# A change to a kernel

A Trainium2 kernel in raw Bass. Each change is traced through the code before it is run; then its result is given, and at the end why.

## The inputs

From the reference program:

~~~python
kernel_name = 'mk_sandwich_d1_jaxref_r2_dba93c'
_drawn_inputs = setup_inputs
def setup_inputs(seed: int=0):
    np.random.seed(seed)
    _w = jnp.asarray
    def _L0_attn_setup():
        import math
        import jax, jax.numpy as jnp
        import numpy as np
        B, S, D, H = (2, 1024, 512, 16)
        HD = D // H
        key = jax.random.key(seed)
        k1, k2, k3 = jax.random.split(key, 3)
        h = jax.random.normal(k1, (B, S, D), dtype=jnp.float32)
        Wqvk = jax.random.normal(k2, (D, 3 * D), dtype=jnp.float32) * (1.0 / math.sqrt(D))
        Wo = jax.random.normal(k3, (D, D), dtype=jnp.float32) * (1.0 / math.sqrt(D))
        return {'h': h, 'Wqvk': Wqvk, 'Wo': Wo}
    _L0_attn_in = _L0_attn_setup()
    def _L0_ffn_setup():
        import jax, jax.numpy as jnp
        import numpy as np
        B, S, D_MODEL, D_FF = (4, 1024, 512, 2048)
        def _quantum_transform(hidden, theta, w_real, w_imag):
            imag = w_imag * jnp.sin(theta + hidden * 0.1)
            quantum_phase = jnp.cos(theta) * w_real + jnp.sin(theta) * w_imag
            return hidden + quantum_phase * imag * 0.1
        key = jax.random.key(seed)
        ks = jax.random.split(key, 8)
        return {'x': jax.random.normal(ks[0], (B, S, D_MODEL), dtype=jnp.float32), 'W1': jax.random.normal(ks[1], (D_MODEL, D_FF), dtype=jnp.float32) * (1.0 / np.sqrt(D_MODEL)), 'b1': jnp.zeros((D_FF,), dtype=jnp.float32), 'quantum_phases': jax.random.normal(ks[2], (D_FF,), dtype=jnp.float32) * (2.0 * np.pi), 'quantum_weights_real': jax.random.normal(ks[3], (D_FF,), dtype=jnp.float32) * 0.1, 'quantum_weights_imag': jax.random.normal(ks[4], (D_FF,), dtype=jnp.float32) * 0.1, 'W2': jax.random.normal(ks[5], (D_FF, D_MODEL), dtype=jnp.float32) * (1.0 / np.sqrt(D_FF)), 'b2': jnp.zeros((D_MODEL,), dtype=jnp.float32)}
    _L0_ffn_in = _L0_ffn_setup()
    _d = {'L0_attn_h': _L0_attn_in['h'], 'L0_attn_Wqvk': _L0_attn_in['Wqvk'], 'L0_attn_Wo': _L0_attn_in['Wo'], 'L0_ffn_W1': _L0_ffn_in['W1'], 'L0_ffn_b1': _L0_ffn_in['b1'], 'L0_ffn_quantum_phases': _L0_ffn_in['quantum_phases'], 'L0_ffn_quantum_weights_real': _L0_ffn_in['quantum_weights_real'], 'L0_ffn_quantum_weights_imag': _L0_ffn_in['quantum_weights_imag'], 'L0_ffn_W2': _L0_ffn_in['W2'], 'L0_ffn_b2': _L0_ffn_in['b2']}
    _x0 = _d['L0_attn_h']
    _d['L0_attn_h'] = jax.random.normal(jax.random.fold_in(jax.random.key(seed), 1), (8, 1024, 512), dtype=_x0.dtype)
    del _x0
    return _d
def setup_inputs(seed=0):
    import zlib
    import numpy as np
    out = dict(_drawn_inputs(seed))
    spreads = {'L0_ffn_b1': (0.0, 0.1), 'L0_ffn_b2': (0.0, 0.1)}
    factors = {'L0_ffn_quantum_phases': 8.0,
     'L0_ffn_quantum_weights_real': 39.4,
     'L0_ffn_quantum_weights_imag': 8.0}
    for name, (base, spread) in spreads.items():
        noise = np.random.default_rng([zlib.crc32(name.encode()), seed]).standard_normal(out[name].shape)
        drawn = base * np.exp(spread * noise) if base else spread * noise
        out[name] = jnp.asarray(drawn.astype(out[name].dtype))
    for name, factor in factors.items():
        out[name] = (out[name] * factor).astype(out[name].dtype)
    return out
~~~

## The kernel

This version passes the check below. Parts that the changes do not touch are left out, as marked.

~~~python
import math
from contextlib import ExitStack
import concourse.bass as bass
from concourse import mybir
F32 = mybir.dt.float32
F32R = mybir.dt.float32r
BF16 = mybir.dt.bfloat16
F16 = mybir.dt.float16
I32 = mybir.dt.int32
ALU = mybir.AluOpType
ACT = mybir.ActivationFunctionType
AX_X = mybir.AxisListType.X
P = 128
BATCH, SEQ, D = 8, 1024, 512
HEADS, HD = 16, 32
FF = 2048
CH = 512
TPC = CH // P
KT = D // P
# ... lines 20 to 23 left out
EPS = 1e-5
# ... lines 25 to 31 left out
def split_weights(block, loads, raw, sem_loaded, sem_hi, sem_lo, after_loads=None, before_loads=None,
# ... lines 33 to 35 left out
    def _(sp):
        if before_loads:
            before_loads(sp)
        for n, (src, _at) in enumerate(loads):
            if n >= R:
                sp.wait_ge(sem_lo, n - R + 1)
            sp.dma_start(raw[n % R], src).then_inc(sem_loaded[n % R], 16)
        if after_loads:
            after_loads(sp)
    @block.scalar
    def _(act):
        for n, (_src, at) in enumerate(loads):
            act.wait_ge(sem_loaded[n % R], 16 * (n // R + 1))
            act.activation(at(0), raw[n % R], ACT.Copy).then_inc(sem_hi, 1)
        if last_scalar:
            last_scalar(act)
    @block.vector
    def _(dve):
        if first_vector:
            first_vector(dve)
        for n, (_src, at) in enumerate(loads):
            dve.wait_ge(sem_hi, n + 1)
            dve.tensor_tensor(at(1), raw[n % R], at(0).bitcast(F32), ALU.subtract).then_inc(sem_lo, 1)
def identity_matrix(pool, tile, sem):
    pool.memset(tile, 0.0).then_inc(sem, 1)
    pool.wait_ge(sem, 1)
    pool.affine_select(out=tile, in_=tile, compare_op=ALU.not_equal, fill=1.0, base=0,
                       pattern=[[-1, P]], channel_multiplier=1).then_inc(sem, 1)
def qkv_phase(nc, x, w_qvk, qk_parts, v_parts):
# ... lines 65 to 71 left out
    with ctx:
        def sb(name, shape, dt=F32):
            return ctx.enter_context(nc.sbuf_tensor(name, shape, dt))
        def sem(name):
            return ctx.enter_context(nc.semaphore("q_" + name))
        w = sb("q_w", [P, 2, KT, 3 * D], F32R)
        raw = sb("q_raw", [P, KT, 3 * D])
        xin = sb("q_x", [P, 2, TPC, D])
# ... lines 80 to 85 left out
        half = sb("q_half", [P, TPC])
        eps = sb("q_eps", [P, TPC])
        ident = sb("q_ident", [P, P])
# ... lines 89 to 92 left out
        pt = ctx.enter_context(nc.psum_tensor("q_pt", [P, 2, CH], F32))
        pm = ctx.enter_context(nc.psum_tensor("q_pm", [P, BANKS, CH], F32))
        w_loaded = [sem(f"w_loaded{n}") for n in range(KT)]
        w_hi, w_lo = sem("w_hi"), sem("w_lo")
        ident_set, half_set = sem("ident_set"), sem("half_set")
        x_loaded = [sem(f"x_loaded{e}") for e in range(2)]
        stats_done, mv_done, normed = sem("stats_done"), sem("mv_done"), sem("normed")
        ve_done, rstd_done = sem("ve_done"), sem("rstd_done")
        tr_done, tr_hi, tr_lo = sem("tr_done"), sem("tr_hi"), sem("tr_lo")
# ... lines 102 to 106 left out
        with nc.Block() as wblock:
# ... lines 108 to 114 left out
            def _(pool):
                identity_matrix(pool, ident[:, :], ident_set)
                pool.memset(half[:, :], -0.5).then_inc(half_set, 1)
                pool.memset(eps[:, :], EPS).then_inc(half_set, 1)
                pool.memset(zeros[:, :, :], 0.0).then_inc(half_set, 1)
                pool.memset(vstage[:, :, :, 0, HD:VF], 1.0).then_inc(half_set, 1)
                pool.memset(vstage[:, :, :, 1:VP, HD:VF], 0.0).then_inc(half_set, 1)
        with nc.Block() as block:
            @block.sync
            def _(sp):
                def load(n, e):
                    sp.dma_start(xin[:, e], x_v[n]).then_inc(x_loaded[e], 16)
                def store(i, e):
                    n = 2 * i + e
                    for m in range(QK):
                        sp.wait_ge(qk_lo, QK * n + m + 1 + QK)
                        sp.dma_start(qk_parts[i, m].rearrange("l p t -> p l t")[:, :, e * CH:(e + 1) * CH],
                                     stage[:, m % STAGE].bitcast(F32)).then_inc(stored[m % STAGE], 16)
                    sp.wait_ge(v_out, TPC * n + TPC + TPC)
                    sp.dma_start(v_parts[i].rearrange("(c t p) f -> c p t f", p=P, t=TPC)[e],
                                 vstage[:, :, :, :, :].rearrange("p t h a f -> p t (h a f)")).then_inc(v_stored, 16)
                for s in (*stored, v_stored):
                    sp.sem_inc(s, START)
                with sp.Fori(0, BATCH - 1) as i:
                    for e in range(2):
                        sp.wait_ge(tr_done, KT * (2 * i + e) + KT)
                        load(2 * i + e + 2, e)
                        store(i, e)
                for e in range(2):
                    store(BATCH - 1, e)
                for s in stored:
                    sp.wait_ge(s, 16 * (QK // STAGE) * NCH + START)
                sp.wait_ge(v_stored, 16 * NCH + START)
            @block.gpsimd
            def _(pool):
                def rstd_of(n, e):
                    pool.wait_ge(mv_done, n + 1)
                    pool.tensor_tensor(ve[:, e], mv[:, e, :, 1], eps[:, :], ALU.add).then_inc(ve_done, 1)
                    pool.wait_ge(ve_done, n + 1)
                    pool.tensor_tensor(rstd[:, e], ve[:, e], half[:, :], ALU.pow).then_inc(rstd_done, 1)
                def v_low_parts(n):
                    for t in range(TPC):
                        m = TPC * n + t
                        pool.wait_ge(v_rest, m + 1 + TPC)
                        pool.tensor_tensor(vstage[:, t, :, 1, 0:HD], vrest[:, t % 2], zeros[:, :, :], ALU.add
                                           ).then_inc(v_second, 1)
                        pool.wait_ge(v_second, m + 1)
                        pool.tensor_tensor(vstage[:, t, :, 2, 0:HD], vrest[:, t % 2], vstage[:, t, :, 1, 0:HD],
                                           ALU.subtract).then_inc(v_out, 1)
                rstd_of(0, 0)
                with pool.Fori(0, BATCH - 1) as i:
                    for e in range(2):
                        rstd_of(2 * i + e + 1, 1 - e)
                        v_low_parts(2 * i + e)
                rstd_of(NCH - 1, 1)
                for n in (NCH - 2, NCH - 1):
                    v_low_parts(n)
            @block.vector
            def _(dve):
                dve.sem_inc(qk_lo, QK)
                dve.sem_inc(v_rest, TPC)
                def ln_stats(n, e, turn):
                    dve.wait_ge(x_loaded[e], 16 * turn)
# ... lines 178 to 191 left out
                def transposed_lo(n, e, k):
                    dve.wait_ge(tr_hi, KT * n + k + 1)
                    dve.tensor_tensor(xT[:, e, 1, k, :], pt[:, k % 2, :], xT[:, e, 0, k, :].bitcast(F32),
                                      ALU.subtract).then_inc(tr_lo, 1)
                def chunk(i, e, last):
# ... lines 197 to 199 left out
                    for kind, m in SCHED:
# ... lines 201 to 203 left out
                        elif m < QK:
                            dve.wait_ge(qk_hi, QK * n + m + 1)
                            dve.tensor_tensor(stage[:, m % STAGE, 1], pm[:, m % BANKS, :],
                                              stage[:, m % STAGE, 0].bitcast(F32), ALU.subtract).then_inc(qk_lo, 1)
                        else:
# ... lines 209 to 211 left out
                            dve.tensor_tensor(vrest[:, t % 2], pm[:, m % BANKS, :].rearrange("p (h f) -> p h f", f=HD),
                                              vstage[:, t, :, 0, 0:HD], ALU.subtract).then_inc(v_rest, 1)
# ... lines 214 to 225 left out
            def _(act):
                act.sem_inc(v_out, TPC)
                def transposed_hi(n, e, k):
                    act.wait_ge(tr_done, KT * n + k + 1)
                    act.activation(xT[:, e, 0, k, :], pt[:, k % 2, :], ACT.Copy).then_inc(tr_hi, 1)
# ... lines 231 to 255 left out
            def _(pe):
                def transposes(n, e, k, first=False):
                    if not (first and k < 2):
                        pe.wait_ge(tr_lo, KT * n + k - 1)
# ... lines 260 to 264 left out
                def output(n, e, m):
# ... lines 266 to 272 left out
                    if m == 0:
                        pe.wait_ge(tr_lo, KT * n + KT)
# ... lines 275 to 308 left out
        for half in range(i // TPC + 1):
# ... lines 310 to 313 left out
LAG = 6
# ... lines 315 to 330 left out
        self.before, self.this, self.after = before, this, after
# ... lines 332 to 343 left out
        for m, (this, before) in enumerate(zip(*self.wo_at)):
# ... lines 345 to 378 left out
def attention_phase(nc, x, w_o, qk_parts, v_parts, x1):
# ... lines 380 to 382 left out
    PR, HR, YR = 5, 10, 4
    LIFT = 8 * math.log(2)
    ctx = ExitStack()
    with ctx:
        def sb(name, shape, dt=F32):
            return ctx.enter_context(nc.sbuf_tensor("a_" + name, shape, dt))
        def ps(name, shape):
            return ctx.enter_context(nc.psum_tensor("a_" + name, shape, F32))
        def sem(name):
            return ctx.enter_context(nc.semaphore("a_" + name))
# ... lines 393 to 400 left out
        ident = sb("ident", [P, P])
# ... lines 402 to 413 left out
        half = sb("half", [P, 1])
        eps = sb("eps", [P, 1])
# ... lines 416 to 421 left out
        w_loaded = [sem(f"w_loaded{n}") for n in range(KT)]
        w_hi, w_lo = sem("w_hi"), sem("w_lo")
        const = sem("const")
# ... lines 425 to 449 left out
        with nc.Block() as wblock:
# ... lines 451 to 463 left out
            def _(pool):
                identity_matrix(pool, ident[:, :], const)
                pool.memset(identb[:, :], 0.0).then_inc(const, 1)
                pool.memset(mask_q[:, :], 0.0).then_inc(const, 1)
                pool.memset(mask_k[:, :], 0.0).then_inc(const, 1)
                pool.wait_ge(const, 5)
                pool.affine_select(out=identb[:, :], in_=identb[:, :], compare_op=ALU.not_equal, fill=1.0, base=0,
                                   pattern=[[-1, P]], channel_multiplier=1)
                pool.affine_select(out=mask_q[:, :], in_=mask_q[:, :], compare_op=ALU.is_ge, fill=MASKED, base=0,
                                   pattern=[[-1, P]], channel_multiplier=1)
                pool.affine_select(out=mask_k[:, :], in_=mask_k[:, :], compare_op=ALU.is_ge, fill=MASKED, base=0,
                                   pattern=[[1, P]], channel_multiplier=-1)
                pool.memset(half[:, :], -0.5)
                pool.memset(eps[:, :], EPS)
                pool.memset(minus[:, :], -1.0)
                pool.memset(lift[:, :], LIFT).then_inc(const, 1)
                for b in range(2):
                    pool.wait_ge(const, 6 + b)
                    pool.memset(kp[b][KQ:KM, :, :].bitcast(F32), 1.0).then_inc(const, 1)
        with nc.Block() as block:
# ... lines 484 to 493 left out
            def _(sp):
                x1_v = x1.rearrange("b (t p) d -> b t p d", p=P)
# ... lines 496 to 499 left out
                def run(i, stage):
                    for u, k in stage.slots:
# ... lines 502 to 516 left out
                        for b, t in stage.tiles(u, k, WO_STORE):
                            sp.wait_ge(y_done, QT * (i + b) + t + 1)
                            sp.dma_start(x1_v[i + b + 2, t], y[:, t % YR, :]).then_inc(y_stored[t % YR], 16)
# ... lines 520 to 534 left out
            def _(pe):
                def piece(b, bank, m):
                    i, half_, heads, n = PIECES[m]
                    diagonal = half_ == i // TPC
                    for s, h in enumerate(heads):
                        last = pe.matmul(pw[:, bank, s * n:(s + 1) * n], qp[b][0:KQ, h, i * P:(i + 1) * P],
                                         kp[b][0:KQ, h, half_ * CH:half_ * CH + n], start=True, stop=not diagonal)
                        if diagonal:
                            last = pe.matmul(pw[:, bank, (s + 1) * n - P:(s + 1) * n], identb[:, :], mask_q[:, :],
                                             start=False, stop=True)
                    return last
# ... lines 546 to 589 left out
                def weigh(i, u, k, t):
                    c, j = STEPS[k]
                    b, v = u % 2, UNITS * i + u
                    first = first_query(k) // P
# ... lines 594 to 627 left out
            def _(act):
                def exponentials(i, u, k):
                    v, off = UNITS * i + u, first_query(k)
                    wait(act, lo_done, NS * v + k - PR + 1)
                    act.wait_ge(st_done, NS * v + k + 1)
                    act.activation(prob[:, k % PR, :, off:QC], pst[:, k % 2, :, off:QC], ACT.Exp, scale=SCALE,
                                   bias=lift[:, :]).then_inc(exp_done, 1)
                def high(i, u, k):
                    v, off = UNITS * i + u, first_query(k)
                    act.wait_ge(exp_done, NS * v + k + 1)
                    wait(act, pv_done, NS * v + k - HR + 1)
                    act.activation(prob_hi[:, k % HR, :, off:QC], prob[:, k % PR, :, off:QC], ACT.Copy
                                   ).then_inc(hi_done, 1)
                def wo_norm(i, t):
                    act.wait_ge(small_done, 4 * (QT * i + t) + 4)
                    act.activation(y[:, t % YR, :], y[:, t % YR, :], ACT.Identity, bias=small[:, t % YR, 3:4],
                                   scale=small[:, t % YR, 1:2]).then_inc(y_norm, 1)
                def run(i, stage):
                    for u, k in stage.slots:
                        if stage.this:
                            exponentials(i, u, k)
                        e = stage.earlier(u, k, 1)
                        if e:
                            high(i, *e)
                        for b, t in stage.tiles(u, k, WO_NORM):
                            wo_norm(i + b, t)
                run_all(act, run)
            @block.vector
            def _(dve):
                def maxima(i, at, before, what, unit, m, bank):
                    dve.wait_ge(work_done, before + at + 1)
                    if what == "piece":
# ... lines 660 to 662 left out
                        dve.tensor_reduce(out, src, AX_X, ALU.max).then_inc(released, 1)
# ... lines 664 to 667 left out
                    else:
# ... lines 669 to 671 left out
                        dve.tensor_scalar(nm[:, 0, :], src, -1.0, None, ALU.mult).then_inc(nm_hi, 1)
                        dve.wait_ge(nm_hi, v + 1)
                        dve.scalar_tensor_tensor(nm[:, 1, :], src, -1.0, nm[:, 0, :].bitcast(F32), ALU.mult,
                                                 ALU.subtract).then_inc(released, 1)
                def sums(i, u, c, t):
# ... lines 677 to 679 left out
                    dve.tensor_reduce(osum[:, t], acc[:, t, 0:HPG * VH].rearrange("p (h a f) -> p h f a", a=VP, f=VF),
                                      AX_X, ALU.add).then_inc(acc_read, 1)
                def normalise(i, u, c):
                    n = NC * (UNITS * i + u) + c
                    dve.wait_ge(acc_read, TQ * (n + 1))
                    dve.reciprocal(rden[:, :, :], osum[:, :, :, HD]).then_inc(rden_done, 1)
# ... lines 686 to 689 left out
                def turned(i, u, c, at, before, bank):
# ... lines 691 to 694 left out
                    dve.tensor_tensor(oT[:, 1, u % UNITS, cols], pw[:, bank, 0:QC],
                                      oT[:, 0, u % UNITS, cols].bitcast(F32), ALU.subtract).then_inc(released, 1)
# ... lines 697 to 732 left out
            def _(pool):
                def low(i, u, k):
                    v, off = UNITS * i + u, first_query(k)
                    pool.wait_ge(hi_done, NS * v + k + 1)
                    pool.tensor_tensor(prob_lo[:, k % HR, :, off:QC], prob[:, k % PR, :, off:QC],
                                       prob_hi[:, k % HR, :, off:QC], ALU.subtract).then_inc(lo_done, 1)
                def wo_small(i, t):
# ... lines 740 to 742 left out
                    pool.tensor_tensor(small[:, s, 0:1], mv[:, s, 1:2], eps[:, :], ALU.add).then_inc(small_done, 1)
                    pool.wait_ge(small_done, c + 1)
                    pool.tensor_tensor(small[:, s, 1:2], small[:, s, 0:1], half[:, :], ALU.pow).then_inc(small_done, 1)
# ... lines 746 to 751 left out
                def wo_add(i, t):
# ... lines 753 to 755 left out
                    pool.tensor_tensor(y[:, s, :], y[:, s, :], xr[:, t % 2, :], ALU.add).then_inc(y_done, 1)
# ... lines 757 to 766 left out
def ffn_phase(nc, x1, w1, b1, phases, w_real, w_imag, w2, b2, out):
    TWO_PI = 2 * math.pi
    TURN = 6.283185
    PI_IN = 3.1415925
    SLOPE = 0.1
    ROUND = 1.5 * 2 ** 23
    C1 = 201 / 32
    C2 = round((TWO_PI - C1) * 2 ** 20) / 2 ** 20
    C3 = TWO_PI - C1 - C2
    NF = FF // P
    HB = 3
    AR = 2
    XS = 32.0
    ROOM = 1 / 256
# ... lines 781 to 786 stand in the diff
    ctx = ExitStack()
    with ctx:
        def sb(name, shape, dt=F32):
            return ctx.enter_context(nc.sbuf_tensor("f_" + name, shape, dt))
        def sem(name):
            return ctx.enter_context(nc.semaphore("f_" + name))
        w1s = sb("w1", [P, 2, KT, FF], F16)
        w2s = sb("w2", [P, 2, NF, D], F16)
        raw = sb("raw", [P, 8, FF])
        xT = sb("xT", [P, 2, 2, KT, CH], F16)
        xin = sb("x", [P, 2, TPC, D])
        work = sb("work", [P, TPC, D])
        act_r = sb("act", [P, AR, 2, CH], F16)
        hidden_work = sb("hidden_work", [P, 4, CH])
        arg = hidden_work[:, 0:2]
# ... lines 802 to 808 stand in the diff
        coef = sb("coef", [P, NF])
# ... lines 810 to 817 stand in the diff
        stats = sb("stats", [P, 2, TPC, 6])
        seen = sb("seen", [P, 1])
        mv = sb("mv", [P, 2, TPC, 2])
        ve = sb("ve", [P, 2, TPC])
        rstd = sb("rstd", [P, 2, TPC])
        half = sb("half", [P, TPC])
        eps = sb("eps", [P, 2, TPC])
        ph = ctx.enter_context(nc.psum_tensor("f_ph", [P, HB, CH], F32))
        pt = ctx.enter_context(nc.psum_tensor("f_pt", [P, CH], F32))
        py = ctx.enter_context(nc.psum_tensor("f_py", [P, TPC, D], F32))
        w_loaded = [sem(f"w_loaded{n}") for n in range(8)]
        w_hi, w_lo = sem("w_hi"), sem("w_lo")
        const, vec_loaded, b2_loaded = sem("const"), sem("vec_loaded"), sem("b2_loaded")
        vec_turned, vec_step, trig = sem("vec_turned"), sem("vec_step"), sem("trig")
        top_turned, top_spread = sem("top_turned"), sem("top_spread")
        x_loaded = [sem(f"x_loaded{e}") for e in range(2)]
        stats_done, mv_done, ve_done, rstd_done = sem("stats_done"), sem("mv_done"), sem("ve_done"), sem("rstd_done")
        normed, tr_done, tr_hi, tr_lo = sem("normed"), sem("tr_done"), sem("tr_hi"), sem("tr_lo")
# ... lines 836 to 840 left out
        x1_v = x1[2:BATCH + 2].rearrange("b (c t p) d -> (b c) p t d", p=P, t=TPC)
        out_v = out.rearrange("b (c t p) d -> (b c) p t d", p=P, t=TPC)
        b2_rows = b2.rearrange("(o d) -> o d", o=1).broadcast_to([P, D])
        def bank_of(f):
            return f % HB if f < NF - 1 else 1
        def freed_at(n, f):
            back = {0: -3, 1: 0, 2: -1, NF - 1: NF - 2}.get(f, f - HB + 1)
            return (max(NF * n + back, 0) if isinstance(n, int) else NF * n + back) + START
        def piece(n, part):
# ... lines 850 to 954 stand in the diff
                def load(n, e):
                    sp.dma_start(xin[:, e], x1_v[n]).then_inc(x_loaded[e], 16)
                def finish(n):
# ... lines 958 to 963 stand in the diff
                        finish(2 * i + e)
                        load(2 * i + e + 2, e)
                for e in range(2):
                    finish(2 * (BATCH - 1) + e)
                sp.wait_ge(y_stored, 16 * NCH + START)
            @block.gpsimd
            def _(pool):
                def rstd_of(number, which):
                    pool.wait_ge(mv_done, number + 1)
# ... lines 973 to 978 stand in the diff
                    rstd_of(2 * n, 0)
                    rstd_of(2 * n + 1, 1)
                rstd_of(2 * NCH - 2, 0)
                rstd_of(2 * NCH - 1, 0)
            @block.vector
            def _(dve):
                def statistics(number, which, src):
                    for t in range(TPC):
                        last = dve.bn_stats(stats[:, which, t, :], src[:, t, :])
                    last.then_inc(stats_done, 1)
                    dve.wait_ge(stats_done, number + 1)
                    dve.tensor_copy(seen[:, :], stats[:, which, 0, 0:1])
                    for t in range(TPC):
                        last = dve.bn_aggr(mv[:, which, t, :], stats[:, which, t, :])
                    last.then_inc(mv_done, 1)
                def scale(number, which, dst, src, done):
                    dve.wait_ge(rstd_done, number + 1)
                    for t in range(TPC):
                        last = dve.tensor_scalar(dst[:, t, :], src[:, t, :], mv[:, which, t, 0:1],
                                                 rstd[:, which, t:t + 1], ALU.subtract, ALU.mult)
                    last.then_inc(done, 1)
                def transposed_lo(n, e, k):
                    dve.wait_ge(tr_hi, KT * n + k + 1)
                    dve.scalar_tensor_tensor(xT[:, e, 1, k, :], pt[:, :], XS, xT[:, e, 0, k, :], ALU.mult, ALU.subtract
                                             ).then_inc(tr_lo, 1)
                def post_read(n):
                    dve.wait_ge(tr_done, KT * min(n + 2, NCH) if isinstance(n, int) else KT * (n + 2))
                    for t in range(TPC):
                        dve.wait_ge(w2_done, TPC * n + t + 1 + START)
                        dve.tensor_tensor(work[:, t, :], py[:, t, :], b2s[:, :], ALU.add).then_inc(y_read, 1)
# ... lines 1009 to 1011 left out
                def post_residual(n, e, number):
                    scale(number, 0, work, work, y_normed)
                    dve.wait_ge(y_normed, n + 1)
                    dve.tensor_tensor(work[:, :, :], work[:, :, :], xin[:, e], ALU.add).then_inc(y_final, 1)
                def activate_lo(F, s, r):
                    dve.wait_ge(act_hi, F + 1)
                    dve.tensor_tensor(act_r[:, r, 1, :], arg[:, s, :], act_r[:, r, 0, :], ALU.subtract
                                      ).then_inc(act_lo, 1)
                def chunk(i, e, first, last):
                    n = 2 * i + e
                    number = 2 * n
                    for f in range(NF):
                        F = NF * n + f
                        s = f % 2
                        if f == READ_AT and not first:
                            post_read(n - 1)
                        dve.wait_ge(arg_done, F + 1)
                        dve.tensor_scalar(whole[:, s, :], arg[:, s, :], ROUND, -ROUND, ALU.add, ALU.add
                                          ).then_inc(whole_done, 1)
                        dve.wait_ge(whole_done, F + 1)
                        dve.tensor_tensor(whole[:, s, :], arg[:, s, :], whole[:, s, :], ALU.subtract
# ... lines 1033 to 1038 stand in the diff
                        if f == POST_AT[0] and not first:
                            post_stats(n - 1, number)
                        if f == POST_AT[1] and not first:
                            post_residual(n - 1, 1 - e, number)
                        if f == STATS_AT and not last:
                            dve.wait_ge(x_loaded[1 - e], 16 * (i + 1 + e))
                            statistics(number + 1, 1, xin[:, 1 - e])
                        if f == APPLY_AT and not last:
                            if not first:
                                dve.wait_ge(y_stored, 16 * n + START)
# ... lines 1049 to 1061 stand in the diff
                    for e in range(2):
                        chunk(i, e, False, False)
                for e in range(2):
                    chunk(BATCH - 1, e, False, e == 1)
                activate_lo(NF * NCH - 1, (NF - 1) % 2, (NF - 1) % AR)
# ... lines 1067 to 1071 left out
            def _(act):
                def transposed_hi(n, e, k):
                    act.wait_ge(tr_done, KT * n + k + 1)
                    act.activation(xT[:, e, 0, k, :], pt[:, :], ACT.Identity, scale=XS).then_inc(tr_hi, 1)
                def activate(n, f, F, s, r):
                    act.wait_ge(q_done, F + 1 + START)
                    act.activation(arg[:, s, :], whole[:, s, :], ACT.Relu, bias=vec[:, 0, f:f + 1]
                                   ).then_inc(relu_done, 1)
                    if f >= AR:
                        act.wait_ge(w2_used, (NF - 1) * n + f - AR + 1)
                    elif f == 0:
                        act.wait_ge(w2_used, (NF - 1) * n)
# ... lines 1084 to 1087 left out
                def chunk(i, e, first, last):
                    n = 2 * i + e
                    for f in range(NF):
                        F = NF * n + f
                        s = f % 2
                        act.wait_ge(h_done, F + 1)
                        if f >= 2 or not first:
                            act.wait_ge(act_lo, F - 1 + START)
                        act.activation(arg[:, s, :], ph[:, bank_of(f), :], ACT.Identity, bias=turn0[:, f:f + 1],
                                       scale=fold[:, 0:1]).then_inc(arg_done, 1)
                        if f >= 1:
                            activate(n, f - 1, F - 1, 1 - s, (f - 1) % AR)
                        elif not first:
                            activate(n - 1, NF - 1, F - 1, 1 - s, (NF - 1) % AR)
                        act.wait_ge(frac_done, F + 1)
# ... lines 1103 to 1110 stand in the diff
                    for e in range(2):
                        chunk(i, e, False, False)
                for e in range(2):
                    chunk(BATCH - 1, e, False, e == 1)
                activate(NCH - 1, NF - 1, NF * NCH - 1, (NF - 1) % 2, (NF - 1) % AR)
            @block.tensor
            def _(pe):
                def transposes(n, e, k, first=False):
                    if not (first and k == 0):
                        pe.wait_ge(tr_lo, KT * n + k)
                    if k == 0:
                        pe.wait_ge(normed, n + 1)
                    for t in range(TPC):
                        last = pe.transpose(pt[:, t * P:(t + 1) * P], work[:, t, k * P:(k + 1) * P], ident[:, :])
                    last.then_inc(tr_done, 1)
                def hidden(n, e, f):
                    pe.wait_ge(q_done, freed_at(n, f))
                    if f == 0:
                        pe.wait_ge(tr_lo, KT * n + KT)
# ... lines 1130 to 1134 left out
                def output(n, f):
                    pe.wait_ge(act_lo, NF * n + f + 1 + START)
                    if f == 0:
                        pe.wait_ge(y_read, TPC * n + START)
                    for t in range(TPC):
                        for j, (a, b) in enumerate(PASSES):
                            last = pe.matmul(py[:, t, :], act_r[:, f % AR, b, t * P:(t + 1) * P], w2s[:, a, f, :],
                                             start=(f == 0 and j == 0), stop=(f == NF - 1 and j == len(PASSES) - 1))
                        if f == NF - 1:
                            last.then_inc(w2_done, 1)
                    if f < NF - 1:
                        last.then_inc(w2_used, 1)
                def chunk(i, e, first, last):
                    n = 2 * i + e
                    for f in range(NF):
                        hidden(n, e, f)
# ... lines 1151 to 1163 stand in the diff
                    for e in range(2):
                        chunk(i, e, False, False)
                for e in range(2):
                    chunk(BATCH - 1, e, False, e == 1)
                for f in range(NF - LAG, NF):
                    output(NCH - 1, f)
def layer(nc, x, w_qvk, w_o, w1, b1, phases, w_real, w_imag, w2, b2, out):
    qk_parts = nc.dram_tensor("qk_parts", [BATCH, 2 * GROUPS, 2, P, SEQ], F32, kind="Internal").ap()
    v_parts = nc.dram_tensor("v_parts", [BATCH, SEQ, VROW], BF16, kind="Internal").ap()
    x1 = nc.dram_tensor("x1", [BATCH + 2, SEQ, D], F32, kind="Internal").ap()
    qkv_phase(nc, x, w_qvk, qk_parts, v_parts)
    attention_phase(nc, x, w_o, qk_parts, v_parts, x1)
    ffn_phase(nc, x1, w1, b1, phases, w_real, w_imag, w2, b2, out)
# ... lines 1177 to 1197 left out
~~~

## The check

Each version is built for the chip and then run in the instruction-level simulator with its race detector on. The run must end, and the outputs must be finite and agree with the reference within bounds. A version can fail by a data race, a semaphore race, a deadlock, NaN or inf, wrong values, a read of memory that it has not written, or a refusal by the build. The simulator fills memory that was never written with NaN and refuses most reads of bytes that still belong to an earlier tile. The race detector takes semaphore waits and drains, with what follows from them, as order. Queue order serves between TensorE's matmuls and transposes, except in the row-tile case below; on another engine it does not order a compute instruction's write after an earlier compute instruction's read, whatever the distance. It also counts as data races, when nothing orders them, two engines on one PSUM bank and 32-partition quadrant, reads included; two matmuls from different row tiles of one tiling mode into one bank and quadrant; and two Pool instructions in which different Q7 cores both read or both write the same 16 partitions, the cores being counted from each operand's start partition. A wait on an engine's compute instruction covers its earlier compute instructions. Most reads of SBUF or PSUM bytes last written under another tensor's name are refused, padding included.

## Change 1, to the kernel above

~~~diff
--- before.py
+++ after.py
@@ -781,6 +781,8 @@
     EXPONENT = 0x7F800000
     TINY = 2.0 ** -60
     LAG = 2
+    TOP = (23, 34)
+    SCALED = (28, 39)
     READ_AT, POST_AT = 2, (3, 5)
     STATS_AT, APPLY_AT = 7, 9
     TR_AT = {11: 0, 12: 1, 13: 2, 14: 3}
@@ -802,7 +804,7 @@
         whole = hidden_work[:, 2:4]
         b2s = sb("b2", [P, D])
         ident = sb("ident", [P, P])
-        ones = sb("ones", [2, P])
+        ones = sb("ones", [1, P])
         vec_rows = sb("vec_rows", [4 * NF, P])
         vec = sb("vec", [P, 4, NF])
         tmp = sb("tmp", [P, 12, NF])
@@ -810,8 +812,7 @@
         turn0 = sb("turn0", [P, NF])
         amax = sb("amax", [P, 2, 6])
         top = sb("top", [P, 2])
-        top_row = sb("top_row", [2, 1])
-        top_diag = sb("top_diag", [2, 2])
+        top_row = sb("top_row", [1, 2])
         pow2 = sb("pow2", [P, 2])
         scale_w = sb("scale_w", [P, 2])
         fold = sb("fold", [P, 4])
@@ -850,105 +851,6 @@
             if n < KT:
                 return w1s[:, part, n, :]
             return w2s[:, part, 4 * (n - KT):4 * (n - KT) + 4, :].rearrange("p k d -> p (k d)")
-        with nc.Block() as wblock:
-            @wblock.sync
-            def _(sp):
-                for n, v in enumerate((b1, phases, w_real, w_imag)):
-                    sp.dma_start(vec_rows[n * NF:(n + 1) * NF, :], v.rearrange("(f p) -> f p", p=P)
-                                 ).then_inc(vec_loaded, 16)
-                for n in range(KT):
-                    sp.dma_start(raw[:, n, :], w1[n * P:(n + 1) * P, :]).then_inc(w_loaded[n], 16)
-                for g in range(NF // 4):
-                    sp.dma_start(raw[:, KT + g, :].rearrange("p (k d) -> p k d", k=4),
-                                 w2.rearrange("(g k p) d -> g p k d", k=4, p=P)[g]).then_inc(w_loaded[KT + g], 16)
-                sp.dma_start(xin[:, 0], x1_v[0]).then_inc(x_loaded[0], 16)
-                sp.dma_start(b2s[:, :], b2_rows).then_inc(b2_loaded, 16)
-            @wblock.vector
-            def _(dve):
-                steps = [0]
-                def then(ins):
-                    steps[0] += 1
-                    ins.then_inc(vec_step, 1)
-                    dve.wait_ge(vec_step, steps[0])
-                bias, th, wr, wi = (vec[:, n, :] for n in range(4))
-                turns, thr, sin_a, cos_a, over, sin_t, cos_t = (tmp[:, n, :] for n in range(7))
-                dve.wait_ge(const, 5)
-                dve.wait_ge(vec_turned, 1)
-                then(dve.tensor_copy(vec[:, :, :].rearrange("p v f -> p (v f)"), pt[:, 0:4 * NF]))
-                then(dve.tensor_scalar(turns, th, 1 / TWO_PI, ROUND, ALU.mult, ALU.add))
-                then(dve.tensor_scalar(turns, turns, -ROUND, None, ALU.add))
-                then(dve.scalar_tensor_tensor(thr, turns, -C1, th, ALU.mult, ALU.add))
-                then(dve.scalar_tensor_tensor(thr, turns, -C2, thr, ALU.mult, ALU.add))
-                then(dve.scalar_tensor_tensor(thr, turns, -C3, thr, ALU.mult, ALU.add))
-                then(dve.tensor_scalar(sin_a, thr, PI_IN, -PI_IN, ALU.min, ALU.max))
-                then(dve.tensor_scalar(cos_a, thr, math.pi / 2, None, ALU.add))
-                then(dve.tensor_scalar(over, cos_a, PI_IN, -TWO_PI, ALU.is_gt, ALU.mult))
-                then(dve.tensor_tensor(cos_a, cos_a, over, ALU.add))
-                then(dve.tensor_scalar(cos_a, cos_a, PI_IN, -PI_IN, ALU.min, ALU.max))
-                then(dve.scalar_tensor_tensor(turn0[:, :], bias, SLOPE, thr, ALU.mult, ALU.add))
-                then(dve.tensor_scalar(turn0[:, :], turn0[:, :], 1 / TWO_PI, None, ALU.mult))
-                dve.wait_ge(trig, 2)
-                then(dve.tensor_tensor(cos_t, cos_t, wr, ALU.mult))
-                then(dve.tensor_tensor(sin_t, sin_t, wi, ALU.mult))
-                then(dve.tensor_tensor(cos_t, cos_t, sin_t, ALU.add))
-                then(dve.tensor_tensor(cos_t, cos_t, wi, ALU.mult))
-                then(dve.tensor_scalar(coef[:, :], cos_t, SLOPE, None, ALU.mult))
-                dve.tensor_reduce(fold[:, 0:1], coef[:, :], AX_X, ALU.max, apply_absolute_value=True)
-                then(dve.tensor_reduce(fold[:, 1:2], bias, AX_X, ALU.max, apply_absolute_value=True))
-                then(dve.tensor_scalar(amax[:, 0, 4:6], fold[:, 0:2], ROOM, None, ALU.mult))
-                then(dve.memset(amax[:, 1, 4:6], 0.0))
-                for n in range(8):
-                    dve.wait_ge(w_loaded[n], 16)
-                    last = dve.tensor_reduce(amax[:, n // KT, n % KT:n % KT + 1], raw[:, n, :], AX_X, ALU.max,
-                                             apply_absolute_value=True)
-                then(last)
-                then(dve.tensor_reduce(top[:, :], amax[:, :, :], AX_X, ALU.max))
-                dve.wait_ge(top_turned, 1)
-                then(dve.tensor_reduce(top_row[:, :], pt[0:2, 0:P], AX_X, ALU.max))
-                then(dve.tensor_scalar(top_diag[:, :], ident[0:2, 0:2], top_row[:, 0:1], None, ALU.mult))
-                dve.wait_ge(top_spread, 1)
-                then(dve.tensor_copy(pow2[:, :], pt[:, 0:2]))
-                then(dve.tensor_scalar(pow2[:, :].bitcast(I32), pow2[:, :].bitcast(I32), EXPONENT, None,
-                                       ALU.bitwise_and))
-                then(dve.tensor_scalar(pow2[:, :], pow2[:, :], 2.0, TINY, ALU.mult, ALU.max))
-                then(dve.reciprocal(scale_w[:, :], pow2[:, :]))
-                then(dve.tensor_scalar(fold[:, 0:1], pow2[:, 0:1], SLOPE / TWO_PI / XS, None, ALU.mult))
-                then(dve.tensor_scalar(fold[:, 1:2], scale_w[:, 0:1], XS, None, ALU.mult))
-                then(dve.tensor_tensor(fold[:, 2:3], fold[:, 1:2], scale_w[:, 1:2], ALU.mult))
-                then(dve.tensor_tensor(fold[:, 3:4], fold[:, 2:3], fold[:, 2:3], ALU.mult))
-                then(dve.tensor_scalar(coef[:, :], coef[:, :], fold[:, 1:2], None, ALU.mult))
-                then(dve.tensor_scalar(bias, bias, fold[:, 1:2], None, ALU.mult))
-                then(dve.tensor_scalar(eps[:, 0, :], eps[:, 0, :], fold[:, 3:4], None, ALU.mult))
-                dve.wait_ge(b2_loaded, 16)
-                then(dve.tensor_scalar(b2s[:, :], b2s[:, :], fold[:, 2:3], None, ALU.mult))
-                for n in range(8):
-                    dve.wait_ge(w_hi, n + 1)
-                    dve.scalar_tensor_tensor(piece(n, 1), raw[:, n, :], scale_w[:, n // KT:n // KT + 1], piece(n, 0),
-                                             ALU.mult, ALU.subtract).then_inc(w_lo, 1)
-            @wblock.scalar
-            def _(act):
-                act.wait_ge(vec_step, 11)
-                act.activation(tmp[:, 5, :], tmp[:, 2, :], ACT.Sin).then_inc(trig, 1)
-                act.activation(tmp[:, 6, :], tmp[:, 3, :], ACT.Sin).then_inc(trig, 1)
-                act.wait_ge(vec_step, 29)
-                for n in range(8):
-                    act.activation(piece(n, 0), raw[:, n, :], ACT.Identity, scale=scale_w[:, n // KT:n // KT + 1]
-                                   ).then_inc(w_hi, 1)
-            @wblock.tensor
-            def _(pe):
-                pe.wait_ge(vec_loaded, 64)
-                pe.wait_ge(const, 5)
-                pe.transpose(pt[:, 0:4 * NF], vec_rows[:, :], ident[0:4 * NF, 0:4 * NF]).then_inc(vec_turned, 1)
-                pe.wait_ge(vec_step, 23)
-                pe.transpose(pt[0:2, 0:P], top[:, :], ident[:, :]).then_inc(top_turned, 1)
-                pe.wait_ge(vec_step, 25)
-                pe.matmul(pt[:, 0:2], ones[:, :], top_diag[:, :], start=True, stop=True).then_inc(top_spread, 1)
-            @wblock.gpsimd
-            def _(pool):
-                identity_matrix(pool, ident[:, :], const)
-                pool.memset(half[:, :], -0.5).then_inc(const, 1)
-                pool.memset(eps[:, :, :], EPS).then_inc(const, 1)
-                pool.memset(ones[:, :], 1.0).then_inc(const, 1)
         with nc.Block() as block:
             @block.sync
             def _(sp):
@@ -958,6 +860,16 @@
                     sp.wait_ge(y_final, n + 1)
                     sp.dma_start(out_v[n], work[:, :, :]).then_inc(y_stored, 16)
                 sp.sem_inc(y_stored, START)
+                for n, v in enumerate((b1, phases, w_real, w_imag)):
+                    sp.dma_start(vec_rows[n * NF:(n + 1) * NF, :], v.rearrange("(f p) -> f p", p=P)
+                                 ).then_inc(vec_loaded, 16)
+                for n in range(KT):
+                    sp.dma_start(raw[:, n, :], w1[n * P:(n + 1) * P, :]).then_inc(w_loaded[n], 16)
+                load(0, 0)
+                for g in range(NF // 4):
+                    sp.dma_start(raw[:, KT + g, :].rearrange("p (k d) -> p k d", k=4),
+                                 w2.rearrange("(g k p) d -> g p k d", k=4, p=P)[g]).then_inc(w_loaded[KT + g], 16)
+                sp.dma_start(b2s[:, :], b2_rows).then_inc(b2_loaded, 16)
                 load(1, 1)
                 with sp.Fori(0, BATCH - 1) as i:
                     for e in range(2):
@@ -973,6 +885,11 @@
                     pool.tensor_tensor(ve[:, which], mv[:, which, :, 1], eps[:, which, :], ALU.add).then_inc(ve_done, 1)
                     pool.wait_ge(ve_done, number + 1)
                     pool.tensor_tensor(rstd[:, which], ve[:, which], half[:, :], ALU.pow).then_inc(rstd_done, 1)
+                identity_matrix(pool, ident[:, :], const)
+                pool.memset(half[:, :], -0.5).then_inc(const, 1)
+                pool.memset(eps[:, :, :], EPS).then_inc(const, 1)
+                pool.memset(ones[:, :], 1.0).then_inc(const, 1)
+                pool.wait_ge(const, 5)
                 rstd_of(0, 1)
                 rstd_of(1, 1)
                 with pool.Fori(1, NCH - 1) as n:
@@ -1033,6 +950,8 @@
                                           ).then_inc(frac_done, 1)
                         if f >= 1 or not first:
                             activate_lo(F - 1, 1 - s, (f - 1) % AR)
+                        if first and f < KT:
+                            weight_lo(KT + f)
                         dve.wait_ge(sin_done, F + 1)
                         dve.scalar_tensor_tensor(whole[:, s, :], arg[:, s, :], coef[:, f:f + 1], ph[:, bank_of(f), :],
                                                  ALU.mult, ALU.add).then_inc(q_done, 1)
@@ -1049,13 +968,82 @@
                             scale(number + 1, 1, work, xin[:, 1 - e], normed)
                         if f in TR_AT and not last:
                             transposed_lo(n + 1, 1 - e, TR_AT[f])
+                steps = [0]
+                def then(ins):
+                    steps[0] += 1
+                    ins.then_inc(vec_step, 1)
+                    dve.wait_ge(vec_step, steps[0])
+                def power_of_two(which):
+                    then(dve.tensor_reduce(top[:, which:which + 1], amax[:, which, :], AX_X, ALU.max))
+                    dve.wait_ge(top_turned, which + 1)
+                    then(dve.tensor_reduce(top_row[:, which:which + 1], pt[0:1, 0:P], AX_X, ALU.max))
+                    dve.wait_ge(top_spread, which + 1)
+                    p2 = pow2[:, which:which + 1]
+                    then(dve.tensor_copy(p2, pt[:, 0:1]))
+                    then(dve.tensor_scalar(p2.bitcast(I32), p2.bitcast(I32), EXPONENT, None, ALU.bitwise_and))
+                    then(dve.tensor_scalar(p2, p2, 2.0, TINY, ALU.mult, ALU.max))
+                    then(dve.reciprocal(scale_w[:, which:which + 1], p2))
+                def largest(n):
+                    dve.wait_ge(w_loaded[n], 16)
+                    return dve.tensor_reduce(amax[:, n // KT, n % KT:n % KT + 1], raw[:, n, :], AX_X, ALU.max,
+                                             apply_absolute_value=True)
+                def weight_lo(n):
+                    dve.wait_ge(w_hi, n + 1)
+                    dve.scalar_tensor_tensor(piece(n, 1), raw[:, n, :], scale_w[:, n // KT:n // KT + 1], piece(n, 0),
+                                             ALU.mult, ALU.subtract).then_inc(w_lo, 1)
+                bias, th, wr, wi = (vec[:, n, :] for n in range(4))
+                turns, thr, sin_a, cos_a, over, sin_t, cos_t = (tmp[:, n, :] for n in range(7))
                 for s in (q_done, y_read, act_lo):
                     dve.sem_inc(s, START)
+                dve.wait_ge(const, 5)
+                dve.wait_ge(vec_turned, 1)
+                then(dve.tensor_copy(vec[:, :, :].rearrange("p v f -> p (v f)"), pt[:, 0:4 * NF]))
+                then(dve.tensor_scalar(turns, th, 1 / TWO_PI, ROUND, ALU.mult, ALU.add))
+                then(dve.tensor_scalar(turns, turns, -ROUND, None, ALU.add))
+                then(dve.scalar_tensor_tensor(thr, turns, -C1, th, ALU.mult, ALU.add))
+                then(dve.scalar_tensor_tensor(thr, turns, -C2, thr, ALU.mult, ALU.add))
+                then(dve.scalar_tensor_tensor(thr, turns, -C3, thr, ALU.mult, ALU.add))
+                then(dve.tensor_scalar(sin_a, thr, PI_IN, -PI_IN, ALU.min, ALU.max))
+                then(dve.tensor_scalar(cos_a, thr, math.pi / 2, None, ALU.add))
+                then(dve.tensor_scalar(over, cos_a, PI_IN, -TWO_PI, ALU.is_gt, ALU.mult))
+                then(dve.tensor_tensor(cos_a, cos_a, over, ALU.add))
+                then(dve.tensor_scalar(cos_a, cos_a, PI_IN, -PI_IN, ALU.min, ALU.max))
+                then(dve.scalar_tensor_tensor(turn0[:, :], bias, SLOPE, thr, ALU.mult, ALU.add))
+                then(dve.tensor_scalar(turn0[:, :], turn0[:, :], 1 / TWO_PI, None, ALU.mult))
+                dve.wait_ge(trig, 2)
+                then(dve.tensor_tensor(cos_t, cos_t, wr, ALU.mult))
+                then(dve.tensor_tensor(sin_t, sin_t, wi, ALU.mult))
+                then(dve.tensor_tensor(cos_t, cos_t, sin_t, ALU.add))
+                then(dve.tensor_tensor(cos_t, cos_t, wi, ALU.mult))
+                then(dve.tensor_scalar(coef[:, :], cos_t, SLOPE, None, ALU.mult))
+                dve.tensor_reduce(fold[:, 0:1], coef[:, :], AX_X, ALU.max, apply_absolute_value=True)
+                then(dve.tensor_reduce(fold[:, 1:2], bias, AX_X, ALU.max, apply_absolute_value=True))
+                then(dve.tensor_scalar(amax[:, 0, KT:KT + 2], fold[:, 0:2], ROOM, None, ALU.mult))
+                then(dve.memset(amax[:, 1, KT:KT + 2], 0.0))
+                for n in range(KT):
+                    last = largest(n)
+                then(last)
+                power_of_two(0)
+                then(dve.tensor_scalar(fold[:, 0:1], pow2[:, 0:1], SLOPE / TWO_PI / XS, None, ALU.mult))
+                then(dve.tensor_scalar(fold[:, 1:2], scale_w[:, 0:1], XS, None, ALU.mult))
+                then(dve.tensor_scalar(coef[:, :], coef[:, :], fold[:, 1:2], None, ALU.mult))
+                then(dve.tensor_scalar(bias, bias, fold[:, 1:2], None, ALU.mult))
                 dve.wait_ge(x_loaded[0], 16)
                 statistics(0, 1, xin[:, 0])
                 scale(0, 1, work, xin[:, 0], normed)
+                for n in range(KT):
+                    weight_lo(n)
                 for k in range(KT):
                     transposed_lo(0, 0, k)
+                for n in range(KT, 2 * KT):
+                    last = largest(n)
+                then(last)
+                power_of_two(1)
+                then(dve.tensor_tensor(fold[:, 2:3], fold[:, 1:2], scale_w[:, 1:2], ALU.mult))
+                then(dve.tensor_tensor(fold[:, 3:4], fold[:, 2:3], fold[:, 2:3], ALU.mult))
+                then(dve.tensor_scalar(eps[:, 0, :], eps[:, 0, :], fold[:, 3:4], None, ALU.mult))
+                dve.wait_ge(b2_loaded, 16)
+                then(dve.tensor_scalar(b2s[:, :], b2s[:, :], fold[:, 2:3], None, ALU.mult))
                 chunk(0, 0, True, False)
                 chunk(0, 1, False, False)
                 with dve.Fori(1, BATCH - 1) as i:
@@ -1103,8 +1091,20 @@
                         act.activation(arg[:, s, :], whole[:, s, :], ACT.Sin, scale=TURN).then_inc(sin_done, 1)
                         if f in TR_AT and not last:
                             transposed_hi(n + 1, 1 - e, TR_AT[f])
+                def weight_hi(n):
+                    act.activation(piece(n, 0), raw[:, n, :], ACT.Identity, scale=scale_w[:, n // KT:n // KT + 1]
+                                   ).then_inc(w_hi, 1)
+                act.wait_ge(vec_step, 11)
+                act.activation(tmp[:, 5, :], tmp[:, 2, :], ACT.Sin).then_inc(trig, 1)
+                act.activation(tmp[:, 6, :], tmp[:, 3, :], ACT.Sin).then_inc(trig, 1)
+                act.wait_ge(vec_step, SCALED[0])
+                for n in range(KT):
+                    weight_hi(n)
                 for k in range(KT):
                     transposed_hi(0, 0, k)
+                act.wait_ge(vec_step, SCALED[1])
+                for n in range(KT, 2 * KT):
+                    weight_hi(n)
                 chunk(0, 0, True, False)
                 chunk(0, 1, False, False)
                 with act.Fori(1, BATCH - 1) as i:
@@ -1151,13 +1151,27 @@
                         if f in TR_AT and not last:
                             transposes(n + 1, 1 - e, TR_AT[f])
                         if f >= LAG:
+                            if first and f - LAG < KT:
+                                pe.wait_ge(w_lo, KT + f - LAG + 1)
                             output(n, f - LAG)
                         elif not first:
                             output(n - 1, NF + f - LAG)
+                def spread(which):
+                    pe.wait_ge(vec_step, TOP[which])
+                    pe.transpose(pt[0:1, 0:P], top[:, which:which + 1], ident[:, :]).then_inc(top_turned, 1)
+                    pe.wait_ge(vec_step, TOP[which] + 1)
+                    pe.matmul(pt[:, 0:2], ones[:, :], top_row[:, which:which + 1].to_broadcast([1, 2]), start=True,
+                              stop=True).then_inc(top_spread, 1)
                 pe.sem_inc(w2_done, START)
-                pe.wait_ge(w_lo, 8)
+                pe.wait_ge(vec_loaded, 64)
+                pe.wait_ge(const, 5)
+                pe.transpose(pt[:, 0:4 * NF], vec_rows[:, :], ident[0:4 * NF, 0:4 * NF]).then_inc(vec_turned, 1)
+                spread(0)
                 for k in range(KT):
                     transposes(0, 0, k, first=True)
+                pe.wait_ge(tr_lo, KT)
+                spread(1)
+                pe.wait_ge(w_lo, KT)
                 chunk(0, 0, True, False)
                 chunk(0, 1, False, False)
                 with pe.Fori(1, BATCH - 1) as i:
~~~

### Trace

1. The diff by hunk.
 - Constants: `TOP = (23, 34)` and `SCALED = (28, 39)` are thresholds on `vec_step`.
 - Shapes: `ones` becomes [1, P], `top_row` [1, 2], and `top_diag` goes.
 - The whole `wblock` goes, with the boundary after it.
 - SP: the vector, w1, x, w2 and b2 loads enter the main block; x goes between w1 and w2.
 - Pool: identity and constants move, then `pool.wait_ge(const, 5)`.
 - DVE chunk: `weight_lo(KT + f)` for f < 4 of the first chunk.
 - DVE prologue: the vector chain, `power_of_two(0)`, statistics, w1 low parts, transposed low parts, `power_of_two(1)`, eps and b2 scaling.
 - ACT prologue: Sin, w1 high parts, transposed high parts, w2 high parts.
 - PE: `spread(0)`, first transposes, `spread(1)`, `w_lo` waits, with an added wait before the early outputs.

2. Do the `vec_step` constants match? Copy from `pt` is 1, the reduction of the phases 2 to 6, `sin_a` 7, `cos_a` 8, `over` 9, `cos_a` 10 and 11, `turn0` 12 and 13. The products give 14 to 17 and `coef` 18. The first fold reduction has no `then`; the second is 19 and its wait covers the first. `amax` columns are 20 and 21, the last w1 maximum 22. In `power_of_two(0)`, top is 23, `top_row` 24, copy 25, mask 26, doubling 27, reciprocal 28. Then `fold` 0 and 1 are 29 and 30, `coef` 31, `bias` 32, the last w2 maximum 33. The second call gives top 34, row 35, copy 36, mask 37, doubling 38, reciprocal 39. These are exactly 23/34 and 28/39. ACT's wait for 11 still names the last `cos_a`.

3. New operands of `spread`. The transpose takes `top[:, which:which + 1]`, [128, 1], with a 128-square identity, giving `pt[0:1, 0:P]`. DVE reduces that row to `top_row[:, which:which + 1]` on partition 0. The matmul has K = 1: `ones` [1, 128] stationary and `top_row` repeated to [1, 2] moving, so `pt[:, 0:2]` is [128, 2]. Each element is the scalar times 1.0, and DVE copies column 0. That equals the diagonal form's value for each column. The moving operand repeats along the free dimension only, so its partition step stays legal. Every byte of `pt` read is written by the preceding PE instruction. `ones` comes from Pool under `const` 5, which PE awaits. The `top` column, `top_row` column and `amax` half read for which = 0 have all been written; the unwritten w2 columns are not touched.

4. Can `pt`, one bank, be used by two engines at once? The vector transpose raises `vec_turned`, and DVE reads it in step 1. `spread(0)` waits for 23. Its row is read in 24, its matmul waits for 24, its result is read in 25. The first transpose for k = 0 skips `tr_lo` but waits for `normed` 1; that increment follows DVE's completed wait for 25. For k = 1, 2, 3 PE waits for `tr_lo` 1, 2, 3. DVE increments that after `tr_hi`, hence after ACT's read too. The new `pe.wait_ge(tr_lo, KT)` closes k = 3 before `spread(1)`. That transpose waits for 34, the matmul for 35, and DVE reads in 36. The next user is `transposes(1, 1, 0)` at f = 11, which waits for `normed` 2, raised far after 36. No overlap remains.

5. Does the prologue deadlock? DVE reaches 22 on SP loads, and 23 to 28 alternate with PE. ACT produces `trig` after 11 and waits for 28. DVE goes on to statistics; Pool's `rstd_of(0, 1)` answers `mv_done` 1, and `scale` raises `normed`. DVE's w1 low parts need `w_hi` 1 to 4, which ACT produces before any transposed high part. PE meanwhile does transpose 0; ACT copies, DVE subtracts, and PE continues through k = 3. PE then waits for 34, which DVE reaches without ACT. ACT waits for 39, which beyond 34 needs only DVE and PE. Finally PE waits for `w_lo` 4, already met. No cycle appears.

6. The first chunk and w2. `piece(4)` holds rows f = 0 to 3, `piece(5)` 4 to 7, `piece(6)` 8 to 11, `piece(7)` 12 to 15. DVE raises `w_lo` to 5, 6, 7, 8 at f = 0, 1, 2, 3. PE at f = 2 waits for 5 before output 0, at f = 3 for 6, at f = 4 for 7, at f = 5 for 8 before output 3. Output 4 needs 6 and output 15 needs 8, both already met. High parts follow because `weight_lo` waits for `w_hi`. Could PE at f = 5 starve DVE at f = 3? DVE there needs `arg_done` 4, fed by hidden 3, which PE issued at its f = 3. At PE's f = 4 the awaited 7 comes at DVE's f = 2. `hidden` 5 needs q for f = 2, obtainable from inputs issued already. DVE places `weight_lo` ahead of its `sin_done` wait, and all four w2 high parts precede ACT's chunk. It advances.

7. The lost boundary. ACT in chunks reads `fold[:, 0:1]` (29), `turn0` (13) and `vec[:, 0]` (32); its wait for 39 covers all. PE's first hidden reads w1 after `w_lo` 4. `raw` read by ACT is covered through DVE's waits: w1 loads before 22, w2 loads before 33. ACT's Sin inputs in `tmp` are not rewritten, and DVE's writes to columns 5 and 6 follow `trig` 2. Pool reads `half` and `eps` after `const` 5.

8. `eps[:, 0, :]` is rewritten by DVE while Pool may be in early `rstd_of`. The first two Pool calls use `which` 1, other bytes. The first with `which` 0 waits for `mv_done` 3, after DVE's completed eps step. `b2s` is scaled after `b2_loaded` and read first by `post_read` in chunk 1. The early `fold[:, 0:2]` maxima are consumed in 20 before 29 and 30 overwrite them. `fold[:, 1:2]` is settled before `coef`, `bias`, and later column 2 use it.

9. Statistics and START. Rewriting `mv`, `stats` and `work` for chunk 1 comes after DVE waits covering statistics 0 and `scale` 0; PE's reads of `work` are covered by the transposed path's `tr_hi`. DVE raises START on `q_done`, `y_read`, `act_lo` before its own later increments; SP and PE likewise keep `y_stored` and `w2_done` first. `load(0, 0)` raises `x_loaded[0]` to 16 and later loads of slot 0 follow `finish(0)`. Vector loads share one semaphore, but only the full 64 is awaited. `ones`, `top_row` and `top_diag` shrink or vanish, so space is no concern.

10. Forecast: no fault is found. The riskiest access is `spread(1)` overwriting `pt` after the first transposes; `pe.wait_ge(tr_lo, KT)` closes it. The remaining doubt is acceptance of the repeated [1, 2] moving operand, on which the Trainium skill gives no prohibition. A pass is expected.

Verdict before the run: it passes the check (chance of passing: 88 in 100).

### Result

The version passed the check. It also gave the right result on a Trainium2 chip.

## Why change 1 passed

A near version deadlocked:

~~~text
DeadlockException: Deadlock detected!
simulate(): machine quiescent with 22 timeline(s) still parked — deadlock:
  core 0 I-16411: parked on SemWait { wait: SyncWait { sync_type: semaphore, id: 189, ant_name: Some("f_mv_done"), wait_mode: sem_ge_imm, wait_value: Some(2), wait_reg: None }, receive_overhead_ns: 35 }
  core 0 I-16569: parked on SemWait { wait: SyncWait { sync_type: semaphore, id: 184, ant_name: Some("f_top_turned"), wait_mode: sem_ge_imm, wait_value: Some(2), wait_reg: None }, receive_overhead_ns: 7 }
[cut]
~~~

From that version to this one:

~~~diff
--- before.py
+++ after.py
@@ -782,6 +782,6 @@
     TINY = 2.0 ** -60
     LAG = 2
-    TOP = (23, 39)
-    SCALED = (28, 44)
+    TOP = (23, 34)
+    SCALED = (28, 39)
     READ_AT, POST_AT = 2, (3, 5)
     STATS_AT, APPLY_AT = 7, 9
~~~

The easiest place to break is the second `vec_step` threshold. DVE's `then` gives 33 to the last w2 maximum and 34 to `dve.tensor_reduce(top[:, which:which + 1], ...)` in `power_of_two(1)`. DVE then stops at `dve.wait_ge(top_turned, which + 1)`, for 2. Only `spread(1)` raises that, after `pe.wait_ge(vec_step, TOP[which])`. With `TOP = (23, 34)` the awaited step is the last one before DVE stops, so PE proceeds. Steps 35 and 36 to 39 follow, and `SCALED = (28, 39)` names the reciprocal that ACT needs.

The near version had 39 in `TOP`. DVE holds `vec_step` at 34 until `top_turned` is 2, and PE raises it only after 39: a cycle. The message prints a wait on `f_top_turned` for 2, which is DVE's. The wait on `f_mv_done` for 2 is Pool's in `rstd_of(1, 1)`, likely a consequence, since DVE never reaches the statistics in its first chunk. Its 44 in `SCALED` was also out of reach: the last `then`, on `b2s`, is step 43; no run shows that fault alone (not run).

The deciding rule comes from the code: a threshold must be reached before the counting engine waits for the waiter's answer.

The trace in hindsight. The forecast was right. Step 2 decided it: its recount of 34 and 39 is exact, and step 5 ran the handshake without a cycle. Step 4 closes the reuse of `pt`, with `pe.wait_ge(tr_lo, KT)` ahead of `spread(1)`. Step 9 is false in "`ones`, `top_row` and `top_diag` shrink or vanish": `top_row` goes from [2, 1] to [1, 2], from 4 to 8 bytes per partition, while the vanished `top_diag` took 8. Step 10's doubt about the repeated [1, 2] moving operand is settled for this operand by the pass and by the separate chip run.

To carry over. When setup work on a counted semaphore is reordered or split, recount each threshold and check that the counting engine reaches it before it waits for the engine that the threshold releases.
